# Layer-0 attention: expansion of the keys by head moved from ScalarE to GpSimd, with the semaphore waits around it

A Trainium2 kernel in raw Bass, reviewed for correctness before it was run.

## The reference

~~~python
import numpy as np
import jax
import jax.numpy as jnp
def _softmax(x, axis=-1):
    return jax.nn.softmax(x, axis=axis)
def _gelu(x):
    return jax.nn.gelu(x, approximate=True)
def _silu(x):
    return jax.nn.silu(x)
def _sigmoid(x):
    return jax.nn.sigmoid(x)
def _layernorm(x, axis=-1, eps=1e-05):
    m = jnp.mean(x, axis=axis, keepdims=True)
    v = jnp.var(x, axis=axis, keepdims=True)
    return (x - m) / jnp.sqrt(v + eps)
def _scatter_add(tgt, idx, src, axis=0):
    return tgt.at[idx].add(src)
def _segment_sum(src, seg, n):
    return jax.ops.segment_sum(src, seg, n)
kernel_name = 'mk_decoder_preln_d2_seqx_r8_5553f2'
def setup_inputs(seed: int=0):
    np.random.seed(seed)
    _w = jnp.asarray
    def _rec_inputs():
        import jax
        import jax.numpy as jnp
        _rk = jax.random.key(seed)
        x = 7.22e-05 + 1 * jax.random.normal(jax.random.fold_in(_rk, 1), (16, 128, 128), jnp.float32)
        _lenS = 128 - jax.random.randint(jax.random.fold_in(_rk, 7), (16,), 0, max(1, 128 // 4) + 1, jnp.int32)
        _lenS2 = 128 - jax.random.randint(jax.random.fold_in(_rk, 8), (16,), 0, max(1, 128 // 4) + 1, jnp.int32)
        _ctx_768P = jax.random.normal(jax.random.fold_in(_rk, 11), (16, 16, 96), jnp.float32)
        _ctx_768c = jax.random.dirichlet(jax.random.fold_in(_rk, 511), 0.3 * jnp.ones((16,), jnp.float32), (16, 128))
        _ctx_768t = jnp.einsum('bsk,bkd->bsd', _ctx_768c, _ctx_768P)
        _ctx_768t = _ctx_768t * jax.lax.rsqrt(jnp.mean(jnp.square(_ctx_768t)) + 1e-12) * 0.953939
        ctx_768 = -0.000191848 + 0.999787 * (_ctx_768t + 0.3 * jax.random.normal(jax.random.fold_in(_rk, 611), (16, 128, 96), jnp.float32))
        return (x, ctx_768)
    x, ctx_768 = _rec_inputs()
    def _L0_attn_setup():
        import jax, jax.numpy as jnp
        import numpy as np
        D_MODEL = 128
        N_HEADS = 16
        key = jax.random.key(seed)
        k1, k2, k3, k4 = jax.random.split(key, 4)
        B, T, D = (4, 256, D_MODEL)
        x = jax.random.normal(k1, (B, T, D), dtype=jnp.float32)
        w_qkv = jax.random.normal(k2, (D, 3 * D), dtype=jnp.float32) / np.sqrt(D)
        w_out = jax.random.normal(k3, (D, D), dtype=jnp.float32) / np.sqrt(D)
        b_out = jax.random.normal(k4, (D,), dtype=jnp.float32) * 0.01
        return {'x': x, 'w_qkv': w_qkv, 'w_out': w_out, 'b_out': b_out}
    _L0_attn_all = _L0_attn_setup()
    _L0_attn_in = {k: v for k, v in _L0_attn_all.items() if k in ('w_qkv', 'w_out', 'b_out')}
    del _L0_attn_all
    def _L0_xattn_setup():
        import jax, jax.numpy as jnp
        import numpy as np
        NUM_HEADS = 16
        CLAMP = 10000.0
        key = jax.random.key(seed)
        ks = jax.random.split(key, 8)
        B, Nq, Nkv, Cq, Ckv = (4, 256, 256, 128, 96)
        s_q = 1.0 / np.sqrt(Cq)
        s_kv = 1.0 / np.sqrt(Ckv)
        return {'query': jax.random.normal(ks[0], (B, Nq, Cq), jnp.float32), 'key_value': jax.random.normal(ks[1], (B, Nkv, Ckv), jnp.float32), 'Wq': jax.random.normal(ks[2], (Cq, Cq), jnp.float32) * s_q, 'bq': jnp.zeros((Cq,), jnp.float32), 'Wk': jax.random.normal(ks[3], (Ckv, Cq), jnp.float32) * s_kv, 'bk': jnp.zeros((Cq,), jnp.float32), 'Wv': jax.random.normal(ks[4], (Ckv, Cq), jnp.float32) * s_kv, 'bv': jnp.zeros((Cq,), jnp.float32), 'Wo': jax.random.normal(ks[5], (Cq, Cq), jnp.float32) * s_q, 'bo': jnp.zeros((Cq,), jnp.float32)}
    _L0_xattn_all = _L0_xattn_setup()
    _L0_xattn_in = {k: v for k, v in _L0_xattn_all.items() if k in ('Wq', 'bq', 'Wk', 'bk', 'Wv', 'bv', 'Wo', 'bo')}
    del _L0_xattn_all
    def _L0_ffn_setup():
        import jax, jax.numpy as jnp
        import numpy as np
        B, S, F, E, K = (4, 128, 128, 8, 2)
        H = 4 * F
        key = jax.random.key(seed)
        ks = jax.random.split(key, 7)
        def xavier(k, shape):
            fan_in, fan_out = (shape[-2], shape[-1])
            scale = jnp.sqrt(6.0 / (fan_in + fan_out))
            return jax.random.uniform(k, shape, jnp.float32, -scale, scale)
        return {'x': jax.random.normal(ks[0], (B, S, F), jnp.float32), 'Wg': xavier(ks[1], (F, E)), 'bg': jnp.zeros((E,), jnp.float32), 'W1': xavier(ks[2], (E, F, H)), 'b1': jnp.zeros((E, H), jnp.float32), 'W2': xavier(ks[3], (E, H, F)), 'b2': jnp.zeros((E, F), jnp.float32)}
    _L0_ffn_all = _L0_ffn_setup()
    _L0_ffn_in = {k: v for k, v in _L0_ffn_all.items() if k in ('Wg', 'bg', 'W1', 'b1', 'W2', 'b2')}
    del _L0_ffn_all
    def _L1_attn_setup():
        import jax, jax.numpy as jnp
        import numpy as np
        N_HEAD = 16
        D_HEAD = 64
        D_MODEL = 128
        SEQ = 256
        BATCH = 2
        key = jax.random.key(seed)
        k1, k2, k3, k4 = jax.random.split(key, 4)
        s = 1.0 / np.sqrt(D_MODEL)
        return {'h': jax.random.normal(k1, (SEQ, BATCH, D_MODEL), dtype=jnp.float32), 'Wq': jax.random.normal(k2, (D_MODEL, N_HEAD * D_HEAD), dtype=jnp.float32) * s, 'Wkv': jax.random.normal(k3, (D_MODEL, 2 * N_HEAD * D_HEAD), dtype=jnp.float32) * s, 'Wo': jax.random.normal(k4, (N_HEAD * D_HEAD, D_MODEL), dtype=jnp.float32) * s}
    _L1_attn_all = _L1_attn_setup()
    _L1_attn_in = {k: v for k, v in _L1_attn_all.items() if k in ('Wq', 'Wkv', 'Wo')}
    del _L1_attn_all
    def _L1_xattn_setup():
        import jax, jax.numpy as jnp
        import numpy as np
        EPS = 1e-08
        key = jax.random.key(seed)
        kv, kt, k1, k2, k3, k4 = jax.random.split(key, 6)
        B, S = (16, 128)
        VD, TD, H = (128, 96, 64)
        visual_features = jax.random.normal(kv, (B, S, VD), dtype=jnp.float32)
        text_features = jax.random.normal(kt, (B, S, TD), dtype=jnp.float32)
        Wv = jax.random.normal(k1, (H, VD), dtype=jnp.float32) * (1.0 / np.sqrt(VD))
        bv = jax.random.normal(k2, (H,), dtype=jnp.float32) * 0.01
        Wt = jax.random.normal(k3, (H, TD), dtype=jnp.float32) * (1.0 / np.sqrt(TD))
        bt = jax.random.normal(k4, (H,), dtype=jnp.float32) * 0.01
        return {'visual_features': visual_features, 'text_features': text_features, 'Wv': Wv, 'bv': bv, 'Wt': Wt, 'bt': bt}
    _L1_xattn_all = _L1_xattn_setup()
    _L1_xattn_in = {k: v for k, v in _L1_xattn_all.items() if k in ('Wv', 'bv', 'Wt', 'bt')}
    del _L1_xattn_all
    def _L1_ffn_setup():
        import jax, jax.numpy as jnp
        import numpy as np
        BLOCK = 16
        _GRID = jnp.array([0.0, 0.5, 1.0, 1.5, 2.0, 3.0, 4.0, 6.0], dtype=jnp.float32)
        _MID = jnp.array([0.25, 0.75, 1.25, 1.75, 2.5, 3.5, 5.0], dtype=jnp.float32)
        def fp4_quant_dequant(x):
            shape = x.shape
            xb = x.reshape(shape[:-1] + (shape[-1] // BLOCK, BLOCK))
            scale = jnp.max(jnp.abs(xb), axis=-1, keepdims=True) / 6.0
            scale = jnp.maximum(scale, jnp.float32(1e-12))
            xn = xb / scale
            idx = jnp.searchsorted(_MID, jnp.abs(xn))
            q = _GRID[idx] * jnp.sign(xn) * scale
            return q.reshape(shape)
        def fp4_linear(x, w):
            xq = fp4_quant_dequant(x)
            wq = fp4_quant_dequant(w)
            return jnp.einsum('bsk,nk->bsn', xq, wq)
        key = jax.random.key(seed)
        k1, k2, k3, k4 = jax.random.split(key, 4)
        H, I = (128, 352)
        x = jax.random.normal(k1, (4, 512, H), dtype=jnp.float32)
        w_gate = jax.random.normal(k2, (I, H), dtype=jnp.float32) * 0.02
        w_up = jax.random.normal(k3, (I, H), dtype=jnp.float32) * 0.02
        w_down = jax.random.normal(k4, (H, I), dtype=jnp.float32) * 0.02
        return {'x': x, 'w_gate': w_gate, 'w_up': w_up, 'w_down': w_down}
    _L1_ffn_all = _L1_ffn_setup()
    _L1_ffn_in = {k: v for k, v in _L1_ffn_all.items() if k in ('w_gate', 'w_up', 'w_down')}
    del _L1_ffn_all
    return {'x': x, 'ctx_768': ctx_768, 'L0_attn_w_qkv': _L0_attn_in['w_qkv'], 'L0_attn_w_out': _L0_attn_in['w_out'], 'L0_attn_b_out': _L0_attn_in['b_out'], 'L0_xattn_Wq': _L0_xattn_in['Wq'], 'L0_xattn_bq': _L0_xattn_in['bq'], 'L0_xattn_Wk': _L0_xattn_in['Wk'], 'L0_xattn_bk': _L0_xattn_in['bk'], 'L0_xattn_Wv': _L0_xattn_in['Wv'], 'L0_xattn_bv': _L0_xattn_in['bv'], 'L0_xattn_Wo': _L0_xattn_in['Wo'], 'L0_xattn_bo': _L0_xattn_in['bo'], 'L0_ffn_Wg': _L0_ffn_in['Wg'], 'L0_ffn_bg': _L0_ffn_in['bg'], 'L0_ffn_W1': _L0_ffn_in['W1'], 'L0_ffn_b1': _L0_ffn_in['b1'], 'L0_ffn_W2': _L0_ffn_in['W2'], 'L0_ffn_b2': _L0_ffn_in['b2'], 'L1_attn_Wq': _L1_attn_in['Wq'], 'L1_attn_Wkv': _L1_attn_in['Wkv'], 'L1_attn_Wo': _L1_attn_in['Wo'], 'L1_xattn_Wv': _L1_xattn_in['Wv'], 'L1_xattn_bv': _L1_xattn_in['bv'], 'L1_xattn_Wt': _L1_xattn_in['Wt'], 'L1_xattn_bt': _L1_xattn_in['bt'], 'L1_ffn_w_gate': _L1_ffn_in['w_gate'], 'L1_ffn_w_up': _L1_ffn_in['w_up'], 'L1_ffn_w_down': _L1_ffn_in['w_down']}
def reference(x, ctx_768, L0_attn_w_qkv, L0_attn_w_out, L0_attn_b_out, L0_xattn_Wq, L0_xattn_bq, L0_xattn_Wk, L0_xattn_bk, L0_xattn_Wv, L0_xattn_bv, L0_xattn_Wo, L0_xattn_bo, L0_ffn_Wg, L0_ffn_bg, L0_ffn_W1, L0_ffn_b1, L0_ffn_W2, L0_ffn_b2, L1_attn_Wq, L1_attn_Wkv, L1_attn_Wo, L1_xattn_Wv, L1_xattn_bv, L1_xattn_Wt, L1_xattn_bt, L1_ffn_w_gate, L1_ffn_w_up, L1_ffn_w_down):
    import jax
    import jax.numpy as jnp
    def _L0_attn_ref(x, w_qkv, w_out, b_out):
        import jax, jax.numpy as jnp
        import numpy as np
        D_MODEL = 128
        N_HEADS = 16
        B, T, D = x.shape
        h = N_HEADS
        Hd = D // h
        qkv = jnp.einsum('btd,de->bte', x, w_qkv).reshape(B, T, 3, h, Hd)
        q = jnp.transpose(qkv[:, :, 0], (0, 2, 1, 3))
        k = jnp.transpose(qkv[:, :, 1], (0, 2, 1, 3))
        v = jnp.transpose(qkv[:, :, 2], (0, 2, 1, 3))
        scale = 1.0 / jnp.sqrt(jnp.array(Hd, dtype=x.dtype))
        logits = jnp.einsum('bhqd,bhkd->bhqk', q, k) * scale
        mask = jnp.tril(jnp.ones((T, T), dtype=x.dtype))
        big_neg = jnp.array(-10000000000.0, dtype=x.dtype)
        logits = logits + (1.0 - mask)[None, None, :, :] * big_neg
        attn = jax.nn.softmax(logits, axis=-1)
        out = jnp.einsum('bhqk,bhkd->bhqd', attn, v)
        out = jnp.transpose(out, (0, 2, 1, 3)).reshape(B, T, D)
        return jnp.einsum('btd,de->bte', out, w_out) + b_out
    def _L0_xattn_ref(query, key_value, Wq, bq, Wk, bk, Wv, bv, Wo, bo):
        import jax, jax.numpy as jnp
        import numpy as np
        NUM_HEADS = 16
        CLAMP = 10000.0
        B, Nq, Cq = query.shape
        Nkv = key_value.shape[1]
        H = NUM_HEADS
        D = Cq // H
        scale = D ** (-0.5)
        q = (query @ Wq + bq).reshape(B, Nq, H, D).transpose(0, 2, 1, 3)
        k = (key_value @ Wk + bk).reshape(B, Nkv, H, D).transpose(0, 2, 1, 3)
        v = (key_value @ Wv + bv).reshape(B, Nkv, H, D).transpose(0, 2, 1, 3)
        attn = jnp.einsum('bhqd,bhkd->bhqk', q, k) * scale
        attn = jnp.clip(attn, -CLAMP, CLAMP)
        attn = jax.nn.softmax(attn, axis=-1)
        attn = jnp.where(jnp.any(jnp.isnan(attn)), jnp.asarray(1.0 / Nkv, attn.dtype), attn)
        x = jnp.einsum('bhqk,bhkd->bqhd', attn, v).reshape(B, Nq, Cq)
        return x @ Wo + bo
    def _L0_ffn_ref(x, Wg, bg, W1, b1, W2, b2):
        import jax, jax.numpy as jnp
        import numpy as np
        B, S, F, E, K = (4, 128, 128, 8, 2)
        H = 4 * F
        gate_probs = jax.nn.softmax(x @ Wg + bg, axis=-1)
        k = K
        _, top_idx = jax.lax.top_k(gate_probs, k)
        expert_mask = jax.nn.one_hot(top_idx, gate_probs.shape[-1], dtype=gate_probs.dtype).sum(-2)
        selected = gate_probs * expert_mask
        selected = selected / (selected.sum(-1, keepdims=True) + 1e-08)
        h = jax.nn.gelu(jnp.einsum('bsf,efh->bseh', x, W1) + b1)
        expert_out = jnp.einsum('bseh,ehf->bsef', h, W2) + b2[None, None]
        return jnp.einsum('bsef,bse->bsf', expert_out, selected)
    def _L1_attn_ref(h, Wq, Wkv, Wo):
        import jax, jax.numpy as jnp
        import numpy as np
        N_HEAD = 16
        D_HEAD = 64
        D_MODEL = 128
        SEQ = 256
        BATCH = 2
        L, B, _ = h.shape
        scale = 1.0 / np.sqrt(D_HEAD).astype(np.float32)
        q = (h @ Wq).reshape(L, B, N_HEAD, D_HEAD)
        k, v = jnp.split(h @ Wkv, 2, axis=-1)
        k = k.reshape(L, B, N_HEAD, D_HEAD)
        v = v.reshape(L, B, N_HEAD, D_HEAD)
        score = jnp.einsum('ibnd,jbnd->ijbn', q, k) * scale
        prob = jax.nn.softmax(score, axis=1)
        vec = jnp.einsum('ijbn,jbnd->ibnd', prob, v).reshape(L, B, N_HEAD * D_HEAD)
        return vec @ Wo
    def _L1_xattn_ref(visual_features, text_features, Wv, bv, Wt, bt):
        import jax, jax.numpy as jnp
        import numpy as np
        EPS = 1e-08
        v = jnp.einsum('bsd,hd->bsh', visual_features, Wv) + bv
        t = jnp.einsum('bsd,hd->bsh', text_features, Wt) + bt
        dots = jnp.einsum('bih,bjh->bij', v, t)
        vn = jnp.linalg.norm(v, axis=-1)
        tn = jnp.linalg.norm(t, axis=-1)
        denom = jnp.maximum(vn[:, :, None] * tn[:, None, :], EPS)
        return dots / denom
    def _L1_ffn_ref(x, w_gate, w_up, w_down):
        import jax, jax.numpy as jnp
        import numpy as np
        BLOCK = 16
        _GRID = jnp.array([0.0, 0.5, 1.0, 1.5, 2.0, 3.0, 4.0, 6.0], dtype=jnp.float32)
        _MID = jnp.array([0.25, 0.75, 1.25, 1.75, 2.5, 3.5, 5.0], dtype=jnp.float32)
        def fp4_quant_dequant(x):
            shape = x.shape
            xb = x.reshape(shape[:-1] + (shape[-1] // BLOCK, BLOCK))
            scale = jnp.max(jnp.abs(xb), axis=-1, keepdims=True) / 6.0
            scale = jnp.maximum(scale, jnp.float32(1e-12))
            xn = xb / scale
            idx = jnp.searchsorted(_MID, jnp.abs(xn))
            q = _GRID[idx] * jnp.sign(xn) * scale
            return q.reshape(shape)
        def fp4_linear(x, w):
            xq = fp4_quant_dequant(x)
            wq = fp4_quant_dequant(w)
            return jnp.einsum('bsk,nk->bsn', xq, wq)
        gate = fp4_linear(x, w_gate)
        y = fp4_linear(x, w_up)
        h = jax.nn.silu(gate) * y
        return fp4_linear(h, w_down)
    x = x + _L0_attn_ref(_layernorm(x, axis=-1), L0_attn_w_qkv, L0_attn_w_out, L0_attn_b_out)
    x = x + _L0_xattn_ref(_layernorm(x, axis=-1), ctx_768, L0_xattn_Wq, L0_xattn_bq, L0_xattn_Wk, L0_xattn_bk, L0_xattn_Wv, L0_xattn_bv, L0_xattn_Wo, L0_xattn_bo)
    x = x + _L0_ffn_ref(_layernorm(x, axis=-1), L0_ffn_Wg, L0_ffn_bg, L0_ffn_W1, L0_ffn_b1, L0_ffn_W2, L0_ffn_b2)
    x = x + _L1_attn_ref(_layernorm(x, axis=-1), L1_attn_Wq, L1_attn_Wkv, L1_attn_Wo)
    x = x + _L1_xattn_ref(_layernorm(x, axis=-1), ctx_768, L1_xattn_Wv, L1_xattn_bv, L1_xattn_Wt, L1_xattn_bt)
    x = x + _L1_ffn_ref(_layernorm(x, axis=-1), L1_ffn_w_gate, L1_ffn_w_up, L1_ffn_w_down)
    return x
_drawn_inputs = setup_inputs
def setup_inputs(seed=0):
    import zlib
    import numpy as np
    out = dict(_drawn_inputs(seed))
    spreads = {'L0_xattn_bq': (0.0, 0.1),
     'L0_xattn_bk': (0.0, 0.8),
     'L0_xattn_bv': (0.0, 0.1),
     'L0_xattn_bo': (0.0, 0.1),
     'L0_ffn_bg': (0.0, 0.1),
     'L0_ffn_b1': (0.0, 0.1),
     'L0_ffn_b2': (0.0, 0.1)}
    factors = {'L1_xattn_bv': 8.0,
     'L1_xattn_bt': 8.0,
     'L1_ffn_w_gate': 8.0,
     'L1_ffn_w_up': 8.0,
     'L1_ffn_w_down': 8.0}
    for name, (base, spread) in spreads.items():
        noise = np.random.default_rng([zlib.crc32(name.encode()), seed]).standard_normal(out[name].shape)
        drawn = base * np.exp(spread * noise) if base else spread * noise
        out[name] = jnp.asarray(drawn.astype(out[name].dtype))
    for name, factor in factors.items():
        out[name] = (out[name] * factor).astype(out[name].dtype)
    return out
~~~

## The kernel before

This version passed the check below.

Parts that the change does not touch are left out, as marked.

~~~python
from contextlib import ExitStack
import concourse.bass as bass
from concourse import mybir
F32 = mybir.dt.float32
F32R = mybir.dt.float32r
BF16 = mybir.dt.bfloat16
ALU = mybir.AluOpType
ACT = mybir.ActivationFunctionType
AX = mybir.AxisListType
B = 16
S = 128
D = 128
C = 96
E = 8
H = 16
HD = D // H
NG = 4
SCALE0 = float(HD) ** -0.5
CLAMP = 10000.0
BIG = float(2 ** 100)
EPS_LN = 1e-5
def wait(eng, sem, t, per=1, plus=0):
# ... lines 23 to 58 left out
def semaphores(nc, tag, names):
    return {n: nc.alloc_semaphore(name=f"{tag}_{n}") for n in names.split()}
# ... lines 61 to 64 left out
class AttentionWeights:
    def __init__(self, sb, tag, cross):
        t = lambda n, shape, dt=F32: sb(f"{tag}_{n}", shape, dt)
        self.tag, self.cross = tag, cross
        KC = C + 1 if cross else D
# ... lines 70 to 78 left out
    def load(self, eng, d, sem):
        one_copy = lambda w: w.rearrange("n g (j c e) -> n g j c e", j=4, c=4)[:, :, :, 0, :]
        eng.dma_start(self.wq[:, :].rearrange("n (g j e) -> n g j e", g=NG, j=4), one_copy(d[self.tag + "_wq"])).then_inc(sem, 16)
        eng.dma_start(self.wk[:, :].rearrange("n (g j e) -> n g j e", g=NG, j=4), one_copy(d[self.tag + "_wk"])).then_inc(sem, 16)
        eng.dma_start(self.wv[:, :], d[self.tag + "_wv"]).then_inc(sem, 16)
        eng.dma_start(self.wo[:, :], d[self.tag + "_wo"]).then_inc(sem, 16)
        eng.dma_start(self.bo[:, :], d[self.tag + "_bo"].broadcast_to([S, D])).then_inc(sem, 16)
        if self.cross:
            for h in range(H):
# ... lines 88 to 93 left out
    def prepare_masks(self, nc, act, M, sem):
        nc.scalar.activation(self.side[:, :], self.sidef[:, :], ACT.Copy).then_inc(sem, 1)
        for p in range(2):
            nc.scalar.activation(M.row[p][:, :].rearrange("p (h q) -> p h q", h=H),
                                 M.ident[:, :].rearrange("p (a q) -> p a q", a=1).broadcast_to([S, H, S]),
                                 ACT.Copy, scale=-BIG).then_inc(sem, 1)
        nc.scalar.activation(self.upper[:, :].rearrange("p (j k) -> p j k", j=4),
                             self.upperf[:, :].rearrange("p (a k) -> p a k", a=1).broadcast_to([S, 4, S]),
                             ACT.Copy, scale=-BIG).then_inc(sem, 1)
        nc.scalar.activation(self.identb[:, :], M.ident[:, :], ACT.Copy).then_inc(sem, 1)
        act.wait_ge(sem, 5)
    def prepare_biases(self, nc, dve, M, sem):
        nc.vector.tensor_copy(self.side[:, :], self.sidef[:, :]).then_inc(sem, 1)
        nc.vector.tensor_copy(self.bqm[:, 0:1], self.bq[:, :]).then_inc(sem, 1)
        nc.vector.tensor_scalar(self.bqm[:, 1:5], M.heads4[:, :], self.bq[:, 0:1], None, ALU.mult).then_inc(sem, 1)
        dve.wait_ge(sem, 3)
def load_block(nc, M, d):
    with ExitStack() as ctx:
        s = semaphores(nc, "load", "x consts weights cleared prepared stats aggr mv")
        with nc.Block() as block:
# ... lines 114 to 127 left out
            @block.gpsimd
            def _(pool):
                nc.gpsimd.memset(M.ones[:, :], 1.0).then_inc(s["cleared"], 1)
                nc.gpsimd.memset(M.minus_clamp[:, :], -CLAMP).then_inc(s["cleared"], 1)
                nc.gpsimd.memset(M.head_ones[:, :], 0.0).then_inc(s["cleared"], 1)
                for p in range(4):
                    nc.gpsimd.memset(M.v_exp[p][:, :, :], 0.0).then_inc(s["cleared"], 1)
                pool.wait_ge(s["cleared"], 7)
                nc.gpsimd.memset(diagonal(M.head_ones[:, :].rearrange("p (g c) -> p g c", g=1)), 1.0).then_inc(s["cleared"], 1)
                pool.wait_ge(s["consts"], 32)
                nc.gpsimd.tensor_scalar(M.copies[:, 0:2], M.signs[:, :], -1.0, None, ALU.mult).then_inc(s["cleared"], 1)
                nc.gpsimd.tensor_scalar(M.copies[:, 2:4], M.signs[:, :], 1.0, None, ALU.add).then_inc(s["cleared"], 1)
                pool.wait_ge(s["cleared"], 10)
                for j, (u, v) in enumerate(((2, 3), (2, 1), (0, 3), (0, 1))):
                    nc.gpsimd.tensor_tensor(M.heads4[:, j:j + 1], M.copies[:, u:u + 1], M.copies[:, v:v + 1], ALU.mult).then_inc(s["cleared"], 1)
                pool.wait_ge(s["cleared"], 14)
            @block.vector
            def _(dve):
# ... lines 146 to 158 left out
def layer0_attention(nc, M, d, tag, cross):
    with ExitStack() as ctx:
        sb = lambda n, shape, dt=F32: ctx.enter_context(nc.sbuf_tensor(f"{tag}_{n}", shape, dt))
        s = semaphores(nc, tag, """variance root rstd cleared masks xn cload front_ps front qd qxx kxx v_exp
            smax_ps maxed m_clip back_ps back mt_hi mt row st_ps probs pv rden o_norm x_done stats aggr mv
            next lt_hi lt_lo lt lrow l_ps clipped biased""")
        MT = 32 + H if cross else H
        MC = 128 if cross else H
        W = M.cross_weights if cross else M.self_weights
# ... lines 168 to 180 left out
        MASKS = 2 if cross else 0
# ... lines 182 to 184 left out
        TOPS = 2, 3, 0, 1
# ... lines 186 to 188 left out
        ROW = 0 if cross else S - 1
        FIRST = -4
        def fronts(t):
            return min(t, B - 4) + 5
        def backs(t):
# ... lines 194 to 196 left out
        def sums(t):
            return t + 4
        with nc.Block() as block:
            @block.sync
            def _(sp):
                def load_context(t):
                    wait(sp, s["front_ps"], fronts(t - 5))
                    sp.dma_start(cb[:, 0:C], d["ctx"][t, :, :]).then_inc(s["cload"], 16)
                def spread_rows(t):
                    p = t % 2
                    wait(sp, s["st_ps"], t, per=NG, plus=-NG)
                    wait(sp, s["mt"], t, plus=1)
                    if cross:
                        sp.dma_start(row[p][0:3, :].bitcast(F32), mt[0:MT, :].bitcast(F32)).then_inc(s["row"], 16)
                        wait(sp, s["l_ps"], t, per=NG, plus=-NG)
                        wait(sp, s["lt_lo"], t, plus=1)
                        sp.dma_start(floor[p][0:3, :].bitcast(F32), lt_parts[0:MT, :].bitcast(F32)).then_inc(s["lrow"], 16)
                    else:
                        sp.dma_start(row[p][ROW:ROW + 1, :].bitcast(F32), mt[0:H, :].bitcast(F32)).then_inc(s["row"], 16)
                if cross:
                    sp.wait_ge(s["masks"], MASKS)
                for t in range(FIRST, B):
                    if cross and valid(t + 4, B):
                        load_context(t + 4)
                    if valid(t + 1, B):
                        spread_rows(t + 1)
                    if not cross and t == 2:
                        M.cross_weights.load(sp, d, s["next"])
            @block.gpsimd
            def _(pool):
                def add_bias(t):
                    pool.wait_ge(s["xn"], t + 1)
                    nc.gpsimd.tensor_tensor(x[:, t, :], x[:, t, :], bo[:, :], ALU.add).then_inc(s["biased"], 1)
                def low_parts(t):
                    wait(pool, s["biased"], min(t + 4, B))
                    wait(pool, s["x_done"], t - 1)
                    wait(pool, s["mt_hi"], t, plus=1)
                    nc.gpsimd.tensor_tensor(mt[32:MT, :], back[(t - 1) % 2][32:MT, 0, :], mt[32:MT, :].bitcast(F32), ALU.subtract).then_inc(s["mt"], 1)
                    wait(pool, s["lt_hi"], t, plus=1)
                    nc.gpsimd.tensor_tensor(lt_parts[32:MT, :], lt[32:MT, :], lt_parts[32:MT, :].bitcast(F32), ALU.subtract).then_inc(s["lt_lo"], 1)
                def residual(t):
                    wait(pool, s["back"], copies(t + 1))
                    wait(pool, s["biased"], t, plus=1)
                    nc.gpsimd.tensor_tensor(x[:, t, :], x[:, t, :], back[(t + 1) % 2][:, 1, :], ALU.add).then_inc(s["x_done"], 1)
                if cross:
                    load_experts(pool, M, d, s["next"])
                else:
                    for p in range(2):
                        nc.gpsimd.memset(floor[p][:, :].bitcast(F32), 0.0).then_inc(s["cleared"], 1)
                    pool.wait_ge(s["cleared"], 2)
                for t in range(FIRST, B + 1):
                    if cross and t >= 0:
                        wait(pool, s["lt_lo"], min(t + 1, B))
                    if valid(t + 4, B):
                        add_bias(t + 4)
                    if valid(t - 1, B):
                        residual(t - 1)
                    if cross and valid(t + 1, B):
                        low_parts(t + 1)
                if cross:
                    pool.wait_ge(s["next"], 16 * 7)
            @block.tensor
            def _(pe):
                def front_part(t):
                    wait(pe, s["front"], fronts(t - 1))
                    wait(pe, s["back"], copies(t))
                    if not cross:
                        wait(pe, s["mt"], min(t + 2, B))
                    mm = None
                    if valid(t + 3, B):
                        f = front[(t - 1) % 4]
                        nc.tensor.matmul(q_ps, wq[:, :], f[:, 2, :], start=True, stop=True)
                        mm = nc.tensor.matmul(k_ps, wk[:, :], f[0:C + 1, 3, :] if cross else f[:, 2, :], start=True, stop=True)
                    if valid(t + 4, B):
                        wait(pe, s["xn"], t, plus=5)
                        mm = nc.tensor.transpose(x_ps, xn[:, :], ident[:, :])
                        if cross:
                            wait(pe, s["cload"], t, per=16, plus=16 * 5)
                            mm = nc.tensor.transpose(c_ps, cb[:, :], ident[:, :])
                    if mm is not None:
                        mm.then_inc(s["front_ps"], 1)
                def back_part(t):
                    wait(pe, s["front"], fronts(t - 1))
                    if valid(t + 1, B):
                        if cross:
                            wait(pe, s["m_clip"], t, plus=2)
                        else:
                            wait(pe, s["maxed"], t, per=NG, plus=2 * NG)
                        mm = nc.tensor.transpose(mt_ps[0:MC, :], m[:, :], ident[:, :])
                    if valid(t - 1, B):
                        wait(pe, s["o_norm"], t)
                        mm = nc.tensor.matmul(y_ps, on[:, :], wo[:, :], start=True, stop=True)
                    mm.then_inc(s["back_ps"], 1)
                def maxima(t):
                    p = t % 2
                    wait(pe, s["maxed"], t, per=NG)
                    wait(pe, s["probs"], t - 2, per=NG, plus=2)
                    if cross:
                        wait(pe, s["clipped"], t - 2, per=NG, plus=2)
                    else:
                        for g in range(NG):
                            nc.tensor.matmul(top_bank[g][:, :], W.identb[:, :], W.upper[:, :], start=True, stop=False, skip_group_check=True)
                    wait(pe, s["kxx"], t, per=4, plus=4)
                    if cross:
                        wait(pe, s["qd"], t, plus=1)
                    q = qd[p] if cross else front[(t - 3) % 4][:, 0, :]
                    for g in TOPS:
                        r = slice(32 * g, 32 * g + 32)
                        nc.tensor.matmul(top_bank[g][:, :], q[r, :], kxx[p][r, :, :].rearrange("p j k -> p (j k)"), start=cross, stop=True,
                                         skip_group_check=True).then_inc(s["smax_ps"], 1)
                def scores(t):
                    wait(pe, s["qxx"], t, per=4, plus=4)
                    wait(pe, s["maxed"], min(t + 1, B - 1), per=NG, plus=NG)
                    wait(pe, s["probs"], t, per=NG)
                    if cross:
                        wait(pe, s["clipped"], t, per=NG)
                    k = front[(t - 3) % 4][:, 1, :]
                    for g in range(NG):
                        r = slice(32 * g, 32 * g + 32)
                        nc.tensor.matmul(score_bank[g][:, :], k[r, :], qxx[t % 4][r, :, :].rearrange("p j q -> p (j q)"), start=True, stop=False,
                                         skip_group_check=True)
                    wait(pe, s["row"], t, per=16, plus=16)
                    for g in range(NG):
                        nc.tensor.matmul(score_bank[g][:, :], side[:, :], row[t % 2][:, g * 512:(g + 1) * 512],
                                         start=False, stop=True, skip_group_check=True).then_inc(s["st_ps"], 1)
                def floors(t, groups):
                    for g in groups:
                        if g == 0:
                            wait(pe, s["lrow"], t, per=16, plus=16)
                        if g >= 2:
                            wait(pe, s["probs"], t, per=NG, plus=g + 1)
                        nc.tensor.matmul(floor_bank[g][:, :], side[:, :], floor[t % 2][:, g * 512:(g + 1) * 512],
                                         start=True, stop=True).then_inc(s["l_ps"], 1)
                def values(t):
                    wait(pe, s["o_norm"], t)
                    wait(pe, s["v_exp"], min(t + 3, B))
                    if valid(t + 3, B):
                        f = front[(t - 1) % 4]
                        mm = nc.tensor.matmul(v_ps, f[0:C + 1, 3, :] if cross else f[:, 2, :], wv[:, :], start=True, stop=True)
                    if valid(t, B):
                        wait(pe, s["clipped" if cross else "probs"], t, per=NG, plus=NG)
                        for part in range(2):
                            for j in range(4):
                                for g in range(NG):
                                    w = v_exp[t % 4][:, 4 * g + j, :] if part == 0 else M.head_ones[:, 32 * j:32 * j + 32]
                                    mm = nc.tensor.matmul(pv_bank[32 * g:32 * g + 32, part * S:(part + 1) * S], w,
                                                          probs[t % 2][:, g, j * S:(j + 1) * S], start=(j == 0), stop=(j == 3))
                    mm.then_inc(s["pv"], 1)
                if cross:
                    pe.wait_ge(s["masks"], MASKS)
                for t in range(FIRST, B + 1):
                    if valid(t, B):
                        scores(t)
                        if cross:
                            floors(t, (0, 1))
                    if t >= -1:
                        back_part(t)
                    if valid(t, B) and cross:
                        floors(t, (2, 3))
                    if valid(t + 2, B):
                        maxima(t + 2)
                    front_part(t)
                    if -3 <= t < B:
                        values(t)
            @block.scalar
            def _(act):
                scales_on_scalar(nc, M, act, s)
                def front_part(t):
                    wait(act, s["front_ps"], fronts(t))
                    wait(act, s["st_ps"], t - 1, per=NG, plus=NG)
                    last = 4 if cross else 3
                    j = slice(0 if valid(t + 3, B) else 2, last if valid(t + 4, B) else 2)
                    nc.scalar.activation(front[t % 4][:, j, :], front_bank[:, :].rearrange("p (j s) -> p j s", j=4)[:, j, :],
                                         ACT.Copy).then_inc(s["front"], 1)
                def split_heads(t):
                    f = front[(t - 3) % 4]
                    wait(act, s["front"], fronts(t - 3))
                    wait(act, s["smax_ps"], t, per=NG, plus=-NG)
                    if cross:
                        nc.scalar.activation(qd[t % 2][:, :], f[:, 0, :], ACT.Identity, bias=W.bqm[:, 0:1]).then_inc(s["qd"], 1)
                    for j in range(4):
                        nc.scalar.activation(kxx[t % 2][:, j, :], f[:, 1, :], ACT.Copy, scale=M.heads4[:, j:j + 1]).then_inc(s["kxx"], 1)
                    for j in range(4):
                        if cross:
                            nc.scalar.activation(qxx[t % 4][:, j, :], f[:, 0, :], ACT.Identity, bias=W.bqm[:, 1 + j:2 + j],
                                                 scale=M.heads4[:, j:j + 1]).then_inc(s["qxx"], 1)
                        else:
                            nc.scalar.activation(qxx[t % 4][:, j, :], f[:, 0, :], ACT.Copy, scale=M.heads4[:, j:j + 1]).then_inc(s["qxx"], 1)
                def exps(t, groups):
                    wait(act, s["pv"], sums(t - 2))
                    for g in groups:
                        wait(act, s["st_ps"], t, per=NG, plus=g + 1)
                        nc.scalar.activation(probs[t % 2][:, g, :], score_bank[g][:, :], ACT.Exp, scale=SCALE0).then_inc(s["probs"], 1)
                def back_part(t):
                    wait(act, s["back_ps"], backs(t))
                    wait(act, s["x_done"], t - 2)
                    if cross and t >= 1:
                        wait(act, s["mt"], min(t, B))
                    j = slice(0 if valid(t + 1, B) else 1, 2 if valid(t - 1, B) else 1)
                    if valid(t + 1, B) and not cross:
                        wait(act, s["row"], t, per=16, plus=16)
                        nc.scalar.activation(mt[0:MT, :], mt_ps[0:MT, :], ACT.Copy).then_inc(s["mt"], 1)
                        j = slice(1, j.stop)
                    if j.stop > j.start:
                        nc.scalar.activation(back[t % 2][:, j, :], front_bank[:, 0:2 * S].rearrange("p (j s) -> p j s", j=2)[:, j, :],
                                             ACT.Copy).then_inc(s["back"], 1)
                def high_parts(t):
                    b = back[(t - 1) % 2]
                    wait(act, s["back"], copies(t - 1))
                    wait(act, s["row"], t, per=16)
                    nc.scalar.activation(mt[0:MT, :], b[0:MT, 0, :], ACT.Copy).then_inc(s["mt_hi"], 1)
                    wait(act, s["lt_lo"], t)
                    nc.scalar.activation(lt[0:MT, :], b[0:MT, 0, :], ACT.Exp, bias=M.minus_clamp[0:MT, :], scale=SCALE0).then_inc(s["lt"], 1)
                    wait(act, s["lt"], t, plus=1)
                    wait(act, s["lrow"], t, per=16)
                    nc.scalar.activation(lt_parts[0:MT, :], lt[0:MT, :], ACT.Copy).then_inc(s["lt_hi"], 1)
                for t in range(FIRST, B + 1):
                    if valid(t, B):
# ... lines 415 to 426 left out
            def _(dve):
                scales_on_vector(nc, M, dve, s)
                def normalise(t):
                    wait(dve, s["front_ps"], fronts(t - 5))
                    nc.vector.tensor_scalar(xn[:, :], x[:, t, :], M.mv[:, t, 0:1], M.rstd[:, t, :],
                                            ALU.subtract, ALU.mult).then_inc(s["xn"], 1)
                def expand_values(t):
                    wait(dve, s["pv"], sums(t - 3))
# ... lines 435 to 437 left out
                def maxima(t):
# ... lines 439 to 443 left out
                    for n, g in enumerate(TOPS):
                        wait(dve, s["smax_ps"], t, per=NG, plus=n + 1)
                        nc.vector.tensor_reduce(mx[:, 4 * g:4 * g + 4], top_bank[g][:, :].rearrange("p (j k) -> p j k", j=4),
                                                AX.X, ALU.max, negate=True).then_inc(s["maxed"], 1)
                    if cross:
                        wait(dve, s["maxed"], t, per=NG, plus=NG)
                        wait(dve, s["back_ps"], backs(t - 2))
                        twice = m_raw[:, :].rearrange("p (a h) -> p a h", a=1).broadcast_to([S, 2, H])
                        nc.vector.tensor_scalar(low_too, twice, CLAMP / SCALE0, -CLAMP / SCALE0,
                                                ALU.min, ALU.max).then_inc(s["m_clip"], 1)
                def clip(t):
                    for g in range(NG):
                        wait(dve, s["probs"], t, per=NG, plus=g + 1)
                        wait(dve, s["l_ps"], t, per=NG, plus=g + 1)
                        nc.vector.scalar_tensor_tensor(probs[t % 2][:, g, :], probs[t % 2][:, g, :], 1.0, floor_bank[g][:, :],
                                                       ALU.min, ALU.max).then_inc(s["clipped"], 1)
                def finish(t):
                    wait(dve, s["pv"], sums(t))
                    nc.vector.reciprocal(rden[:, :], pv_bank[:, S:2 * S]).then_inc(s["rden"], 1)
                    wait(dve, s["rden"], t, plus=1)
                    wait(dve, s["back_ps"], backs(t) if t else 0)
                    nc.vector.tensor_tensor(on[:, :], pv_bank[:, 0:S], rden[:, :], ALU.mult).then_inc(s["o_norm"], 1)
                def statistics(t):
                    wait(dve, s["x_done"], t, plus=1)
# ... lines 468 to 502 left out
def gate_block(nc, M, d):
    with ExitStack() as ctx:
        sb = lambda n, shape, dt=F32: ctx.enter_context(nc.sbuf_tensor(f"gate_{n}", shape, dt))
# ... lines 506 to 509 left out
        NB = B // 4
        with nc.Block() as block:
# ... lines 512 to 546 left out
            def _(act):
                scales_on_scalar(nc, M, act, s)
                for q in range(NB):
                    wait(act, s["xt_ps"], q, per=4, plus=4)
                    wait(act, s["logit_ps"], q, plus=-1)
                    nc.scalar.activation(xt[q % 2][:, :], turn[q % 2][:, :], ACT.Copy).then_inc(s["xt"], 1)
                    nc.scalar.activation(M.xt_hi[:, q, :], turn[q % 2][:, :], ACT.Copy).then_inc(s["hi"], 1)
                    if q == 1:
                        nc.scalar.activation(M.w1_hi[:, :, :], M.w1[:, :, :], ACT.Copy).then_inc(s["w_hi"], 1)
                act.wait_ge(s["load"], 16 * 12)
                nc.scalar.activation(M.wa[:, :], M.mlp_w[:, :, :], ACT.Abs).then_inc(s["w_parts"], 1)
# ... lines 558 to 562 left out
            def _(dve):
                scales_on_vector(nc, M, dve, s)
                def normalise(q):
                    wait(dve, s["xt_ps"], q, per=4, plus=-4)
                    for j in range(4):
                        nc.vector.tensor_scalar(xn[q % 2][j][:, :], M.x[:, 4 * q + j, :], M.mv[:, 4 * q + j, 0:1],
                                                M.rstd[:, 4 * q + j, :], ALU.subtract, ALU.mult).then_inc(s["xn"], 1)
                def low_rows(q):
                    wait(dve, s["hi"], q, plus=1)
# ... lines 572 to 589 left out
def expert_block(nc, M, d):
    with ExitStack() as ctx:
        sb = lambda n, shape, dt=F32: ctx.enter_context(nc.sbuf_tensor(f"experts_{n}", shape, dt))
# ... lines 593 to 599 left out
        NB = B // 4
        FIRST_BIAS = 3
        with nc.Block() as block:
# ... lines 603 to 655 left out
            def _(act):
# ... lines 657 to 664 left out
                for q in range(2):
                    for e in range(E):
                        gelu(q, e)
                        k = q * E + e - FIRST_BIAS - 1
                        if 0 <= k < NB:
                            wait(act, s["sel_ps"], k, plus=1)
                            wait(act, s["b2_ps"], k)
                            nc.scalar.activation(selt[:, :], selt_bank[0:E, :], ACT.Copy).then_inc(s["selt"], 1)
                with act.Fori(2, NB) as q:
                    for e in range(E):
                        gelu(q, e)
            @block.vector
            def _(dve):
                def take(q, e):
                    wait(dve, s["down"], q, per=E, plus=e + 1)
                    for j in range(4):
                        if e > 0:
                            wait(dve, s["x_done"], q, per=4 * E, plus=4 * e + j - 3)
                        nc.vector.scalar_tensor_tensor(M.x[:, 4 * q + j, :], down_bank[e % 2][:, j * S:(j + 1) * S],
                                                       sel[:, 4 * q + j, e:e + 1], M.x[:, 4 * q + j, :],
                                                       ALU.mult, ALU.add).then_inc(s["x_done"], 1)
                done = [0]
                def then(ins):
# ... lines 688 to 690 left out
                V = nc.vector
# ... lines 692 to 711 left out
                then(V.reciprocal(r1[:, :, 0], r1[:, :, 0]))
                V.tensor_tensor(sel[:, :, :], p[:, :, :], wide(r1), ALU.mult).then_inc(s["sel"], 1)
                dve.wait_ge(s["sel"], 1)
                cut = lambda t: t.rearrange("p (n k) -> p n k", k=16)
# ... lines 716 to 746 left out
def turn_block(nc, M):
    with ExitStack() as ctx:
        s = semaphores(nc, "turn3", "variance root rstd xn xt_ps hi lo clear")
        xn = [[ctx.enter_context(nc.sbuf_tensor(f"turn3_xn{p}{j}", [S, D], F32)) for j in range(4)] for p in range(2)]
        N = B // 4
        of = lambda t, q: t[:, :, 4 * q:4 * q + 4]
        turned = lambda p: M.bank[p][:, :].rearrange("p (j s) -> p s j", j=4)
        with nc.Block() as block:
            @block.gpsimd
            def _(pool):
                for j in range(2):
                    r = slice(64 * (1 - j), 64 * (1 - j) + 64)
                    nc.gpsimd.memset(M.ke[r, :, j, :], 0.0).then_inc(s["clear"], 1)
                    pool.wait_ge(s["clear"], j + 1)
                for p in range(2):
                    nc.gpsimd.memset(M.ptx[p][:, :, :], 0.0).then_inc(s["clear"], 1)
                pool.wait_ge(s["clear"], 4)
            @block.vector
            def _(dve):
                scales_on_vector(nc, M, dve, s)
                def normalise(q):
                    wait(dve, s["xt_ps"], q, plus=-1)
                    for j in range(4):
                        t = 4 * q + j
                        nc.vector.tensor_scalar(xn[q % 2][j][:, :], M.x[:, t, :], M.mv[:, t, 0:1], M.rstd[:, t, :],
                                                ALU.subtract, ALU.mult).then_inc(s["xn"], 1)
                def low(q):
                    wait(dve, s["hi"], q, plus=1)
# ... lines 775 to 792 left out
            def _(act):
                scales_on_scalar(nc, M, act, s)
                for q in range(N):
                    wait(act, s["xt_ps"], q, plus=1)
                    nc.scalar.activation(of(M.over_xhi, q), turned(q % 2), ACT.Copy).then_inc(s["hi"], 1)
                act.wait_ge(s["hi"], N)
def batch_attention(nc, M, d):
    with ExitStack() as ctx:
        sb = lambda n, shape, dt=F32: ctx.enter_context(nc.sbuf_tensor(f"over_{n}", shape, dt))
# ... lines 802 to 804 left out
        PAIR, HB, G, QUADS = H // 2, 64, S // 8, 4
# ... lines 806 to 815 left out
        MASKS = 2
        USES = []
# ... lines 818 to 824 left out
        with nc.Block() as block:
# ... lines 826 to 893 left out
            def _(act):
                def keys(t, r):
# ... lines 896 to 898 left out
                    for j in range(2):
                        h = slice(HB * j, HB * j + HB)
                        nc.scalar.activation(ke[h, r, j, :], ring[at_block(t, r, 1) % 3][h, :], ACT.Copy).then_inc(s["ke"], 1)
                def values(t):
                    act.wait_ge(s["ring_ps"], at_value(t, 1) + 1)
                    wait(act, s["o_ps"], t, plus=-2)
                    nc.scalar.activation(v[t % 3][:, 1, :], ring[at_value(t, 1) % 3][:, :], ACT.Copy).then_inc(s["v1"], 1)
                def exps(t):
                    act.wait_ge(s["less"], t + 1)
                    nc.scalar.activation(p[t % 2][:, :, :], p[t % 2][:, :, :], ACT.Exp, scale=float(HB) ** -0.5).then_inc(s["exps"], 1)
                def weighted(t):
                    act.wait_ge(s["o_ps"], t + 1)
                    wait(act, s["y_ps"], t, plus=-1)
                    nc.scalar.activation(ot[t % 2][:, 4:8, :], o_bank[1][:, :].rearrange("p (r q) -> p r q", r=4), ACT.Copy).then_inc(s["o1"], 1)
                def result(t):
                    act.wait_ge(s["y_ps"], t + 1)
                    nc.scalar.activation(yt[:, 8 * t:8 * t + 8, :], y_bank[:, 0:S].rearrange("p (s i) -> p s i", i=B),
                                         ACT.Copy).then_inc(s["y"], 1)
                for t in range(G + 3):
                    if t < G and t % 4 == 0:
# ... lines 919 to 930 left out
            def _(dve):
# ... lines 932 to 949 left out
                def normalise(t):
# ... lines 951 to 956 left out
                    dve.wait_ge(s["inv"], t + 1)
                    nc.vector.tensor_tensor(p[t % 2][:, :, :], p[t % 2][:, :, :], wide(inv), ALU.mult).then_inc(s["scaled"], 1)
                    dve.wait_ge(s["scaled"], t + 1)
                    wait(dve, s["spread"], t, per=4, plus=-4)
# ... lines 961 to 967 left out
                nc.vector.tensor_scalar(rows[:, :, :], M.over_rowf[:, :].rearrange("p (a k) -> p a k", a=1).broadcast_to([128, H, 32]),
                                        -BIG, None, ALU.mult).then_inc(s["masks"], 1)
                for t in range(G + 3):
                    if t < G and t % 4 == 0:
# ... lines 972 to 979 left out
            @block.gpsimd
            def _(pool):
                for t in range(G):
                    for c in range(4):
                        r = slice(32 * c, 32 * c + 32)
                        pool.wait_ge(s["turned"], t + 1)
                        wait(pool, s["o_ps"], t, plus=-1)
                        nc.gpsimd.tensor_copy(ptx[t % 2][r, :, r], pt[t % 2][r, :, :]).then_inc(s["spread"], 1)
def back_block(nc, M, tag):
    with ExitStack() as ctx:
        s = semaphores(nc, tag, "y_ps x_done stats aggr mv part")
        part = [[ctx.enter_context(nc.sbuf_tensor(f"{tag}_part{p}{j}", [D, S], F32)) for j in range(4)] for p in range(2)]
        N = B // 4
        with nc.Block() as block:
            @block.scalar
            def _(act):
                def four(q, p):
                    for j in range(4):
                        wait(act, s["y_ps"], q, plus=-1)
                        nc.scalar.activation(part[p][j][:, :], M.yt_all[:, :, 4 * q + j], ACT.Copy).then_inc(s["part"], 1)
                both(act, N, four)
            @block.tensor
# ... lines 1002 to 1033 left out
def cosine_block(nc, M, d):
    with ExitStack() as ctx:
        one = lambda n, shape, dt=F32: ctx.enter_context(nc.sbuf_tensor(f"cos_{n}", shape, dt))
# ... lines 1037 to 1039 left out
        HC = 128
        second = slice(64, 128)
        N = B // 2
# ... lines 1043 to 1049 left out
        with nc.Block() as block:
# ... lines 1051 to 1106 left out
            def _(act):
                scales_on_scalar(nc, M, act, s)
                def turned(u):
                    wait(act, s["xt_ps"], u, plus=1)
                    wait(act, s["vt_ps"], u)
                    nc.scalar.activation(xt[:, :, :], turn_bank[:, 0:2 * S].rearrange("p (j s) -> p j s", j=2), ACT.Copy).then_inc(s["xt"], 1)
                    nc.scalar.activation(ct[:, :, :], turn_bank[0:C, 2 * S:4 * S].rearrange("p (j s) -> p j s", j=2), ACT.Copy).then_inc(s["ct"], 1)
                def biased(u, p):
                    wait(act, s["vt_ps"], u, plus=1)
# ... lines 1116 to 1138 left out
            def _(dve):
                scales_on_vector(nc, M, dve, s)
                def normalise(u, p):
                    wait(dve, s["xt_ps"], u, plus=-1)
                    for j in range(2):
                        t = 2 * u + j
                        nc.vector.tensor_scalar(xn[p][:, j, :], M.x[:, t, :], M.mv[:, t, 0:1], M.rstd[:, t, :],
                                                ALU.subtract, ALU.mult).then_inc(s["xn"], 1)
                def low_squares(u, p):
                    wait(dve, s["sq"], u, per=4, plus=4)
# ... lines 1149 to 1173 left out
ROUND = float(2 ** 22)
def fp4_step(nc, k, c):
    V = nc.vector
# ... lines 1177 to 1195 left out
def signed_step(nc, k, c):
    V = nc.vector
# ... lines 1198 to 1216 left out
STEPS = 9
SIGNED_STEPS = 7
I = 352
IC = (128, 128, 96)
def mlp_block(nc, M, d, out):
    with ExitStack() as ctx:
        one = lambda n, shape: ctx.enter_context(nc.sbuf_tensor(f"mlp_{n}", shape, F32))
# ... lines 1224 to 1226 left out
        IP = 3 * 128
# ... lines 1228 to 1232 left out
        N = B // 2
# ... lines 1234 to 1397 left out
def build(nc, d, out, stop=99):
    M = Memory()
    with ExitStack() as ctx:
        sb = lambda n, shape, dt=F32: ctx.enter_context(nc.sbuf_tensor(n, shape, dt))
        M.bank = [ctx.enter_context(nc.psum_tensor(f"bank{i}", [128, 512], F32)) for i in range(8)]
# ... lines 1403 to 1416 left out
        sbe = lambda n, shape, dt=F32: experts.enter_context(nc.sbuf_tensor(n, shape, dt))
        M.wg, M.bg, M.b2, M.falling = sbe("wg", [D, E]), sbe("bg", [1, E]), sbe("b2", [E, D]), sbe("falling", [S, E])
        M.w1, M.w2, M.b1 = sbe("w1", [D, E, 512]), sbe("w2", [128, E, 4, D]), sbe("b1", [128, E, 4])
        with ExitStack() as ctx0:
            sb0 = lambda n, shape, dt=F32: ctx0.enter_context(nc.sbuf_tensor(n, shape, dt))
# ... lines 1422 to 1432 left out
        if stop > 2:
            with ExitStack() as ctx0:
                sb0 = lambda n, shape, dt=F32: ctx0.enter_context(nc.sbuf_tensor(n, shape, dt))
# ... lines 1436 to 1444 left out
        if stop > 3:
            with ExitStack() as ctx0:
                sb0 = lambda n, shape, dt=F32: ctx0.enter_context(nc.sbuf_tensor(n, shape, dt))
# ... lines 1448 to 1455 left out
        if stop > 5:
            with ExitStack() as ctx0:
                sb0 = lambda n, shape, dt=F32: ctx0.enter_context(nc.sbuf_tensor(n, shape, dt))
# ... lines 1459 to 1462 left out
def kernel(**inputs):
# ... lines 1464 to 1468 left out
    d = {k: nc.dram_tensor(f"in_{k}", a.shape, mybir.dt.from_np(a.dtype), kind="ExternalInput").ap()
         for k, a in arrays.items()}
    out = nc.dram_tensor("out", (B, S, D), F32, kind="ExternalOutput").ap()
# ... lines 1472 to 1474 left out
def layout(i):
# ... lines 1476 to 1501 left out
    HB = 64
# ... lines 1503 to 1521 left out
~~~

## The change

ScalarE made four masked copies of each batch item's keys (`kxx`), one ACTIVATE per head of a group. The change makes them with one GpSimd `tensor_tensor`, which multiplies the keys, broadcast over the four copies, by the `heads4` masks, broadcast over the positions. `kxx` now counts one increment per item instead of four. ScalarE waits for GpSimd before it overwrites the keys, and GpSimd takes on the wait for TensorE's use of the old copies.

~~~diff
--- before.py
+++ after.py
@@ -226,11 +226,19 @@
             def _(pool):
                 def add_bias(t):
                     pool.wait_ge(s["xn"], t + 1)
                     nc.gpsimd.tensor_tensor(x[:, t, :], x[:, t, :], bo[:, :], ALU.add).then_inc(s["biased"], 1)
+                def split_keys(t):
+                    wait(pool, s["front"], fronts(t - 3))
+                    wait(pool, s["smax_ps"], t, per=NG, plus=-NG)
+                    nc.gpsimd.tensor_tensor(kxx[t % 2][:, :, :],
+                                            front[(t - 3) % 4][:, 1, :].rearrange("p (a k) -> p a k", a=1).broadcast_to([128, 4, S]),
+                                            M.heads4[:, :].rearrange("p (j a) -> p j a", a=1).broadcast_to([128, 4, S]),
+                                            ALU.mult).then_inc(s["kxx"], 1)
                 def low_parts(t):
                     wait(pool, s["biased"], min(t + 4, B))
                     wait(pool, s["x_done"], t - 1)
+                    wait(pool, s["kxx"], min(t + 2, B))
                     wait(pool, s["mt_hi"], t, plus=1)
                     nc.gpsimd.tensor_tensor(mt[32:MT, :], back[(t - 1) % 2][32:MT, 0, :], mt[32:MT, :].bitcast(F32), ALU.subtract).then_inc(s["mt"], 1)
                     wait(pool, s["lt_hi"], t, plus=1)
                     nc.gpsimd.tensor_tensor(lt_parts[32:MT, :], lt[32:MT, :], lt_parts[32:MT, :].bitcast(F32), ALU.subtract).then_inc(s["lt_lo"], 1)
@@ -252,8 +260,12 @@
                     if valid(t - 1, B):
                         residual(t - 1)
                     if cross and valid(t + 1, B):
                         low_parts(t + 1)
+                    if cross and t >= 0:
+                        wait(pool, s["lt_lo"], min(t + 2, B))
+                    if valid(t + 3, B):
+                        split_keys(t + 3)
                 if cross:
                     pool.wait_ge(s["next"], 16 * 7)
             @block.tensor
             def _(pe):
@@ -295,9 +307,9 @@
                         wait(pe, s["clipped"], t - 2, per=NG, plus=2)
                     else:
                         for g in range(NG):
                             nc.tensor.matmul(top_bank[g][:, :], W.identb[:, :], W.upper[:, :], start=True, stop=False, skip_group_check=True)
-                    wait(pe, s["kxx"], t, per=4, plus=4)
+                    wait(pe, s["kxx"], t, plus=1)
                     if cross:
                         wait(pe, s["qd"], t, plus=1)
                     q = qd[p] if cross else front[(t - 3) % 4][:, 0, :]
                     for g in TOPS:
@@ -363,20 +375,19 @@
                 scales_on_scalar(nc, M, act, s)
                 def front_part(t):
                     wait(act, s["front_ps"], fronts(t))
                     wait(act, s["st_ps"], t - 1, per=NG, plus=NG)
+                    wait(act, s["kxx"], t)
                     last = 4 if cross else 3
                     j = slice(0 if valid(t + 3, B) else 2, last if valid(t + 4, B) else 2)
                     nc.scalar.activation(front[t % 4][:, j, :], front_bank[:, :].rearrange("p (j s) -> p j s", j=4)[:, j, :],
                                          ACT.Copy).then_inc(s["front"], 1)
                 def split_heads(t):
                     f = front[(t - 3) % 4]
                     wait(act, s["front"], fronts(t - 3))
-                    wait(act, s["smax_ps"], t, per=NG, plus=-NG)
                     if cross:
+                        wait(act, s["smax_ps"], t, per=NG, plus=-NG)
                         nc.scalar.activation(qd[t % 2][:, :], f[:, 0, :], ACT.Identity, bias=W.bqm[:, 0:1]).then_inc(s["qd"], 1)
-                    for j in range(4):
-                        nc.scalar.activation(kxx[t % 2][:, j, :], f[:, 1, :], ACT.Copy, scale=M.heads4[:, j:j + 1]).then_inc(s["kxx"], 1)
                     for j in range(4):
                         if cross:
                             nc.scalar.activation(qxx[t % 4][:, j, :], f[:, 0, :], ACT.Identity, bias=W.bqm[:, 1 + j:2 + j],
                                                  scale=M.heads4[:, j:j + 1]).then_inc(s["qxx"], 1)
~~~

## The check

The check is the build for the chip, then a run in the instruction-level simulator with its race detector on. The run must end, and the outputs must be finite and agree with the reference within bounds. The ways it can end:

A. it passes
B. a data race: two accesses to the same memory (SBUF, PSUM or DRAM) that nothing orders, a PSUM bank conflict among them
C. a semaphore race: a wait that different increments can meet, or an increment or clear that is not ordered with a wait and can change what the wait sees
D. deadlock or hang: instructions wait on each other for ever, whether the build finds the cycle, the simulator stops, or the run times out
E. NaN or inf turns up in an output or on the way
F. wrong values: finite, but they differ from the reference by more than the check allows
G. a read of memory that was never written or still holds another tile's data, or an access out of bounds
H. the build refuses the kernel: no space, an operand or instruction that the hardware rules do not allow, or a check of the builder such as low-precision accumulation
I. the chip stops the program with an error

## The review, before the run

**`kxx[2]`: GpSimd writes, TensorE reads.** `split_keys(t)` waits for `smax_ps >= 4(t-1)`, which covers `maxima(0..t-2)`. `maxima(t-2)` was the last reader of slot `t % 2`. TensorE waits with `wait(pe, s["kxx"], t, plus=1)`, and item t raises the count to t+1. Sixteen items give sixteen increments. The only visible `per=4` wait on `kxx` was converted.

**`front[4]`: ScalarE writes, GpSimd now reads.** Item t's keys are written at trip t-3. `split_keys(t)` waits for `fronts(t-3)`: item 0 waits for 2, item 15 for 17, and 17 is the total. `front_part(t)` overwrites item t-1's keys, and the new `wait(act, s["kxx"], t)` means `split_keys(t-1)` has finished. At t=1, slot 1 waits for count 1; at t=12, slot 0 waits for count 12. Both are right.

**TensorE's view of `front`.** In self-attention `maxima` reads `front[(t - 3) % 4][:, 0, :]`. It now learns of ScalarE's write through GpSimd: `front`, then `kxx`. That chain is complete. In cross-attention `qd` still orders ScalarE directly.

**The `smax_ps` wait dropped from self-attention's `split_heads`.** It no longer protects `kxx` there. `qxx[t % 4]` was last read by `scores(t-4)`. `front_part(t-3)`, earlier on ScalarE, waits for `st_ps >= 4(t-3)`, which is exactly `scores(0..t-4)`. `qd` is used only in cross and keeps its wait.

**PSUM banks.** The `maxed`, `probs` and `clipped` waits before the `top_bank` writes are unchanged. Self-attention's first write of those banks already came before the `kxx` wait, so bank safety did not rest on it.

**Deadlock.** TensorE's `maxima(t+2)` at trip t needs GpSimd's trip t-1. That trip needs ScalarE's `back_part(t-1)`, `front_part(t-1)` and, in cross, `high_parts(t)`. These need TensorE only through trip t-1. In cross, `scores(t)` already needed `low_parts(t)` from the same GpSimd trip.

GpSimd's self-waits are also reachable. `low_parts(t)` asks for `kxx >= min(t+2, B)`, and t+2 calls precede it until all 16 are done. At trips 15 and 16, `lt_lo >= min(t+2, B)` asks for 16, the total. At start-up `split_keys(0)` runs in trip -3, before `maxima(0)` in TensorE's trip -2.

**Operands.** Both inputs broadcast to [128, 4, 128] and match the output. The same `rearrange`/`broadcast_to` form is used on `M.ident`. `heads4` has four columns and is finished in `load_block`. All operands are in SBUF, so GpSimd may use them. The weights are loaded on SP without a bitcast, which points to F32 for `front`. If `kxx` is F32R, `low_parts` already writes an F32R tile from GpSimd.

**Numerics.** The masks are 0 or 1, so the product equals the former scaled copy.

**Least trusted place.** The code drains GpSimd around `low_parts`, which covers only partitions 32 to 47. The new drain is `if cross and t >= 0: wait(pool, s["lt_lo"], min(t + 2, B))`. `low_parts(0)` runs at t=-1, where the guard skips the wait, although `lt_lo >= 1` would be meaningful. `split_keys(2)` can therefore start beside the second subtraction of `low_parts(0)`.

The Trainium skill's GPSIMD Engine Reference says that consecutive Pool instructions do not form a barrier between the cores. It asks for a wait where one instruction reads partitions that another core wrote in the preceding one. Here the two touch different tensors: `lt`/`lt_parts` against `front`, `heads4` and `kxx`. They also raise different semaphores, and no visible consumer infers one from the other. In `batch_attention`, GpSimd issues copies on successive quadrants with no drain between them and passed. The gap looks harmless, but the purpose of the drains cannot be read from the code.

Hidden lines, such as ScalarE's loop order and the tile dtypes, leave a remainder.

A 0.67, B 0.09, C 0.07, D 0.05, E 0.01, F 0.03, G 0.01, H 0.06, I 0.01

Forecast: A

## The result

The version failed with a data race.

~~~text
RaceCondition: Serialization hazard (Pool instruction with Q7 core 0 reading SBUF partitions 32-47 then Pool instruction with Q7 core 2 reading SBUF partitions 32-47): the earlier instruction is Pool instruction #84 and engine Pool is only synchronized with Pool instructions through #82 when the current instruction issues; two Q7 cores both reading, or both writing, the same 16 SBUF partitions at the same time can corrupt data and hang the Pool engine (seen on trn2 hardware). Make the Pool engine wait for the earlier instruction's completion before it issues the current one.
Earlier instruction:
I-2524 :  PL TensorTensor wait:S[cross_lt_hi]>=1 out=[dt.float32r@cross_lt_parts_set+4096:[[128, 16], [1, 128]]] in=[dt.float32@cross_lt_set+4096:[[128, 16], [1, 128]], dt.float32@cross_lt_parts_set+4096:[[128, 16], [1, 128]]] op=AluOpType.subtract  update:S[cross_lt_lo]++1
Current instruction:
I-2527 :  PL TensorTensor wait:S[cross_smax_ps]>=4 out=[dt.float32@cross_kxx0_set:[[512, 128], [1, 512]]] in=[dt.float32@cross_front3_set+128:[[512, 128], [0, 4], [1, 128]], dt.float32@heads4_set:[[4, 128], [1, 4], [0, 128]]] op=AluOpType.mult  update:S[cross_kxx]++1
~~~

## The repair

A later version passed the same check. Against the failing version:

~~~diff
--- before.py
+++ after.py
@@ -255,19 +255,19 @@
                 for t in range(FIRST, B + 1):
                     if cross and t >= 0:
                         wait(pool, s["lt_lo"], min(t + 1, B))
                     if valid(t + 4, B):
                         add_bias(t + 4)
                     if valid(t - 1, B):
                         residual(t - 1)
                     if cross and valid(t + 1, B):
                         low_parts(t + 1)
-                    if cross and t >= 0:
+                    if cross and t >= -1:
                         wait(pool, s["lt_lo"], min(t + 2, B))
                     if valid(t + 3, B):
                         split_keys(t + 3)
                 if cross:
                     pool.wait_ge(s["next"], 16 * 7)
             @block.tensor
             def _(pe):
                 def front_part(t):
                     wait(pe, s["front"], fronts(t - 1))
~~~

## Why

**The two instructions.** The earlier one waits for `S[cross_lt_hi]>=1` and raises `cross_lt_lo`. That is the second subtraction in `low_parts(0)`, because `wait(pool, s["lt_hi"], t, plus=1)` asks for 1 at t=0. The loop calls `low_parts(t + 1)`, so this is trip -1.

The current one waits for `S[cross_smax_ps]>=4`, writes `kxx0` and reads `front3`. In `split_keys`, `per=NG, plus=-NG` gives 4·2-4 = 4 for item 2. The other indices agree: 2 % 2 = 0 and (2-3) % 4 = 3. The loop calls `split_keys(t + 3)`, so this is also trip -1, just after the subtraction.

**What stood between them.** Between the two, only this wait asks for `lt_lo`:

`if cross and t >= 0:` / `wait(pool, s["lt_lo"], min(t + 2, B))`

At trip -1 the guard is false. The waits inside `split_keys(2)` are on `front` (4) and `smax_ps` (4), and neither shows that the subtraction has finished. `low_parts(0)` had drained the earlier full-width work of the loop with `biased` (4) and `kxx` (2); its `x_done` count is -1, since no `residual` had run. That fits the message's "only synchronized with Pool instructions through #82". The subtraction is #84.

**Why it counts as a race.** The two share no tensor. They share SBUF partitions. The subtraction covers `[32:MT]` with MT = 32 + H = 48, so partitions 32 to 47, and the message gives those to Q7 core 0. `split_keys` covers all 128 partitions, and there the message gives 32 to 47 to core 2. The work thus appears to be dealt to the cores in sixteens from each instruction's start partition. Two cores could read the same sixteen partitions at once, and the checker refuses that whatever the bytes are.

**The off-by-one.** The older wait at the top of the loop asks for `min(t + 1, B)` and is guarded by `t >= 0`. It targets `low_parts(t)`, made in the previous trip and first at trip -1, so trip 0 is its first useful trip. The new wait comes after `low_parts(t + 1)` of its own trip, which first runs at t = -1. From trip 0 on, the new wait asks for t+2 and covers `low_parts(t + 1)` correctly, so trip -1 was the only gap of this kind.

Self-attention has no `low_parts` on Pool. Its Pool work in the loop is full-width, so it does not meet this case.

**The repair.** One line changes, `t >= 0` to `t >= -1`. At trip -1 Pool now waits for `lt_lo >= min(1, B)` = 1. Only the second subtraction of `low_parts(0)` can supply that increment, so `split_keys(2)` issues after it has completed. This cures the overlap. It adds a real completion wait, as the message demands, and does not hide the pair from the check. At trips -4 to -2 there is no `low_parts`, and the guard still skips the wait.

The repair touches nothing else, so the `kxx` count of one per item, the `front_part` wait on `kxx` and the moved `smax_ps` wait had no part in the failure. After the repair the older wait at the top of the loop looks redundant, since the preceding trip has already waited for the same count. Dropping it is not run.

**Not settled.** The message names only the reads. Both instructions also write partitions 32 to 47 through what it treats as different cores, and whether that would be reported separately is not shown. What instruction #83 is cannot be read for certain either. By code order it would be the first subtraction of `low_parts(0)`.

## On a chip

By the tool message it can do harm: two Q7 cores reading the same 16 partitions at the same time "can corrupt data and hang the Pool engine (seen on trn2 hardware)". The GPSIMD Engine Reference of the Trainium skill supports an overlap in time, since consecutive Pool instructions do not hold the cores back from each other. But it gives core k partitions 16k to 16k+15, which by itself would put 32 to 47 on core 2 in both instructions, and it describes stale reads and not this read-against-read harm. No chip run of this kernel is shown, so whether this one overlap would occur in real timing is open.

## The review in hindsight

The review found the exact spot, down to `low_parts(0)` at t=-1 and `split_keys(2)`, and then closed it wrongly: "Here the two touch different tensors". It assumed that a Pool hazard must run through shared bytes or a consumer's inference, and so left B at 0.09.

The code spoke against that. `low_parts` waits for `kxx` yet reads nothing from `kxx`. It also waits for `biased` and `x_done`, whose data its subtractions do not use. Together those counts cover every full-width Pool instruction issued before it in the loop. The wait at the top of the loop holds `add_bias`, which touches only `x` and `bo`, until `lt_lo`. These waits have no data reason, so they state a rule: the instruction starting at partition 32 never overlaps a full-width one. "The purpose of the drains cannot be read from the code" was too weak, because the rule could be read even if its cause could not, and trip -1 broke it.

The comparison with `batch_attention` also failed. Its successive copies take disjoint quadrants `r`, and copies that share an `r` start at the same partition. It has no full-width instruction beside a partial one, so its passing says nothing about this pair.

## What to carry to other kernels

When work moves to GpSimd, list each Pool instruction's start partition and width, and look for instructions, adjacent or not, that cover the same partitions from different starts. If both read, or both write, those partitions, they need a completion wait or an explicit drain between them even if they share no tensor. Waits with no data reason can be evidence of such a rule, so check that each new instruction keeps it. When a guarded wait is placed elsewhere in a loop, work out its first useful trip again from the call it covers.
